# A change to a kernel

A Trainium2 kernel in raw Bass. Each change is traced through the code before it is run; then its result is given, and at the end why.

## The inputs

From the reference program:

~~~python
kernel_name = 'mk_lm_tower_d1_tok_ids1024_r4_8096b7'
~~~

The reference program's inputs, by name, type and shape:

~~~text
x: int32 [32, 128]
L0_tok_emb_W: float32 [256, 64]
L0_tok_emb_b: float32 [256]
L0_tok_Wq: float32 [256, 256]
L0_tok_bq: float32 [256]
L0_tok_Wk: float32 [256, 256]
L0_tok_bk: float32 [256]
L0_tok_Wv: float32 [256, 256]
L0_tok_bv: float32 [256]
L0_tok_Wo: float32 [256, 256]
L0_tok_bo: float32 [256]
L0_attn_Wq: float32 [256, 256]
L0_attn_Wk: float32 [256, 256]
L0_attn_Wv: float32 [256, 256]
L0_attn_Wbeta: float32 [256, 16]
L0_attn_Wg: float32 [256, 256]
L0_attn_Wout: float32 [256, 256]
L0_attn_ln_g: float32 [256]
L0_attn_ln_b: float32 [256]
L0_ffn_gate_w: float32 [32, 256]
L0_ffn_gate_b: float32 [32]
L0_ffn_w1: float32 [32, 257, 1024]
L0_ffn_w2: float32 [32, 1025, 256]
~~~

## The kernel

This version passes the check below. Parts that the changes do not touch are left out, as marked.

~~~python
import concourse.bass as bass
from concourse import mybir
from contextlib import ExitStack
F32 = mybir.dt.float32
I32 = mybir.dt.int32
ALU = mybir.AluOpType
ACT = mybir.ActivationFunctionType
AX = mybir.AxisListType
P = 128
B, T = 32, 128
E, C = 256, 64
H, D = 16, 16
X, HID, TOPK = 32, 1024, 8
KT = E // P
PAIRS = B // 2
HP = H // 2
GB = P // H
QB = P // X
# ... lines 19 to 24 stand in the diff
class Chain:
    def __init__(self, eng, sem):
        self.eng, self.sem, self.base, self.k, self.i, self.per, self.first = eng, sem, 0, 0, None, 0, 0
    def value(self):
        if self.i is None:
            return self.base + self.k
        return self.i * self.per + (self.base + self.k - self.first * self.per)
    def link(self, ins):
        self.k += 1
        ins.then_inc(self.sem, 1)
        self.eng.wait_ge(self.sem, self.value())
    def enter(self, i, per, first=0):
        self.base, self.k, self.i, self.per, self.first = self.base + self.k, 0, i, per, first
    def leave(self, end):
        assert self.k == self.per, (self.k, self.per)
        self.base, self.k, self.i = self.base + (end - self.first) * self.per, 0, None
def tower(nc, a, out):
    with ExitStack() as life:
        sems = {}
        fresh = []
        def sem(name):
            assert name not in sems, name
            sems[name] = life.enter_context(nc.semaphore(name))
            if "chain" not in name:
                fresh.append(sems[name])
            return sems[name]
        def sb(ctx, name, shape, dt=F32, side=None):
            return ctx.enter_context(nc.sbuf_tensor(name, shape, dt, **({"side": side} if side else {})))
        def pb(ctx, name, width):
            return ctx.enter_context(nc.psum_tensor(name, [P, width], F32))
        def start(sp):
# ... lines 56 to 62 stand in the diff
        m["mhalf"] = sb(life, "mhalf", [P, PAIRS])
        for name, shape in (("w_out", [P, KT, E]), ("ln_gb", [P, 2, KT]), ("gb", [P, 1])):
            m[name] = sb(life, name, shape)
        tables = life.enter_context(ExitStack())
        m["h_tab"] = sb(tables, "h_tab", [P, PAIRS, E], side="right")
        m["g_tab"] = sb(tables, "g_tab", [P, PAIRS, E], side="right")
        m["onehot"] = sb(tables, "onehot", [P, PAIRS, T], side="right")
        m["ao"] = [sb(tables, f"ao{i}", [P, QB, KT, T], side="right") for i in range(2)]
        m["sel"] = sb(tables, "sel", [P, 4, 32], side="right")
        for name, shape in (("cnt", [P, PAIRS]), ("stats6", [P, PAIRS, 6]), ("same_half", [P, P]), ("gw", [X, E])):
            m[name] = sb(tables, name, shape, side="right")
        held = life.enter_context(ExitStack())
        m["w_all"] = sb(held, "w_all", [P, KT, NPROJ])
        with ExitStack() as front:
# ... lines 77 to 81 left out
        with ExitStack() as front:
            recurrent_inputs(nc, a, m, sem, lambda n, s, d=F32: sb(front, n, s, d))
        with ExitStack() as mid:
            recurrence(nc, a, m, sem, lambda n, s, d=F32: sb(mid, n, s, d), lambda n, w: pb(mid, n, w))
        held.close()
        for name, shape in (("h2", [P, B, E]), ("picked", [P, QUADS, T]), ("merged", [P, KT, X, B]),
                            ("b1_sb", [X, HID]), ("b2_sb", [X, E])):
            m[name] = sb(life, name, shape)
        weights = life.enter_context(ExitStack())
        m["w1_sb"] = [sb(weights, "w1_sb0", [P, QB, KT, HID])]
        m["w2_sb"] = [sb(weights, "w2_sb0", [P, QB, HT, E])]
        with ExitStack() as mid:
            def replace_tables():
                tables.close()
# ... lines 96 to 105 stand in the diff
    ch.link(nc.vector.tensor_tensor(var, six[:, :, 2], six[:, :, 5], ALU.add))
    nc.vector.scalar_tensor_tensor(tmp, tmp, 0.25, tmp, ALU.mult, ALU.mult)
    nc.vector.tensor_scalar(mean, mean, 0.5, None, ALU.mult)
    ch.link(nc.vector.tensor_scalar(var, var, 1.0 / E, eps, ALU.mult, ALU.add))
    return nc.vector.tensor_tensor(var, var, tmp, ALU.add)
def inverse_root(nc, ch, x, y, t):
    ch.link(nc.vector.tensor_scalar(t.bitcast(I32), x.bitcast(I32), 1, None, ALU.logical_shift_right))
    ch.link(nc.vector.tensor_scalar(y.bitcast(I32), t.bitcast(I32), -1.0, float(0x5F3759DF), ALU.mult, ALU.add))
    for _ in range(3):
        ch.link(nc.vector.scalar_tensor_tensor(t, y, -0.5, y, ALU.mult, ALU.mult))
        ch.link(nc.vector.tensor_tensor(t, t, x, ALU.mult))
        ch.link(nc.vector.scalar_tensor_tensor(y, t, 1.5, y, ALU.add, ALU.mult))
def bcast_rows(vec, parts=P):
    return vec.partition_broadcast(parts)
def token_attention(nc, a, m, sem, sb):
    ident, onehot, h_tab = m["ident"], m["onehot"], m["h_tab"]
# ... lines 122 to 127 left out
    tok = sb("tok", [P, PAIRS, T], I32)
# ... lines 129 to 144 left out
    with ExitStack() as ctx:
        ps = [ctx.enter_context(nc.psum_tensor(f"s_ps{i}", [P, 512], F32)) for i in range(8)]
        block = ctx.enter_context(nc.Block())
        ld_w = [sem(f"ld_w{n}") for n in range(4)]
        ld_e, ld_bq, ld_bv, ld_x = (sem(n) for n in ("ld_e", "ld_bq", "ld_bv", "ld_x"))
# ... lines 150 to 156 stand in the diff
                w = ("L0_tok_Wq", "L0_tok_Wk", "L0_tok_Wv", "L0_tok_Wo")[n]
                sp.dma_start(w_nat[:, n], a[w].rearrange("(k p) i -> p k i", p=P)).then_inc(ld_w[n], 16)
            for n in range(2):
                weights(n)
            for s in range(2):
                src = a["x"].rearrange("(r s) t -> s r t", s=2)[s]
                sp.dma_start(tok[s * C:(s + 1) * C], src.partition_broadcast(C)).then_inc(ld_x, 16)
            for n in range(2, 4):
                weights(n)
            m["start"](sp)
        @block.scalar
        def _(act):
            act.dma_start(emb_w[:], a["L0_tok_emb_W"].rearrange("(k p) c -> p k c", p=P)).then_inc(ld_e, 16)
            act.dma_start(emb_bc[:], a["L0_tok_emb_b"].rearrange("(k p) -> p k", p=P), allow_slow_non_contiguous=True).then_inc(ld_e, 16)
            act.dma_start(bqk[:, 0], a["L0_tok_bq"].rearrange("(k p) -> p k", p=P), allow_slow_non_contiguous=True).then_inc(ld_bq, 16)
            act.dma_start(bqk[:, 1], a["L0_tok_bk"].rearrange("(k p) -> p k", p=P), allow_slow_non_contiguous=True).then_inc(ld_bq, 16)
            act.dma_start(bv_b[:], bcast_rows(a["L0_tok_bv"])).then_inc(ld_bv, 16)
            act.dma_start(bo_b[:], bcast_rows(a["L0_tok_bo"])).then_inc(ld_bv, 16)
            nc.scalar.preload_act_table(ACT.Ln)
            def copy_weights(n):
                act.wait_ge(w_tp, START + n + 1)
                nc.scalar.copy(w_t[:, n], ps[n][:].rearrange("p (k o) -> p k o", k=KT)).then_inc(w_cp, 1)
            for n in range(2):
                copy_weights(n)
            act.wait_ge(c1_ok, START + 1)
            nc.scalar.activation(cnt1[:], cnt1[:], ACT.Ln).then_inc(ln_ok, 1)
            for n in range(2, 4):
                copy_weights(n)
            act.wait_ge(ln_ok, START + 1)
            nc.scalar.preload_act_table(ACT.Exp)
            for k in range(2):
                act.wait_ge(c_mm, START + k + 1)
                nc.scalar.copy(logc[:, k * PAIRS // 2:(k + 1) * PAIRS // 2], ps[6 + k][:].rearrange("p (r c) -> p r c", c=C))
            for k in range(KT):
                act.wait_ge(s_mm, START + k + 1)
# ... lines 192 to 198 stand in the diff
            for s in range(2):
                pch.link(nc.gpsimd.iota(cid[s * C:(s + 1) * C], pattern=[[0, 1]], base=0, channel_multiplier=1,
                                        allow_small_or_imprecise_dtypes=True))
            pch.link(nc.gpsimd.memset(m["mhalf"][:], -0.5))
            for s in range(2):
                pch.link(nc.gpsimd.memset(row_half[s * C:(s + 1) * C, s:s + 1], 1.0))
                pch.link(nc.gpsimd.memset(row_half[s * C:(s + 1) * C, 1 - s:2 - s], 0.0))
            pch.link(nc.gpsimd.memset(col_head[:], 1.0))
            pch.link(nc.gpsimd.affine_select(out=col_head[:], in_=col_head[:], compare_op=ALU.is_ge, fill=0.0,
                                             base=0, pattern=[[-D, GB]], channel_multiplier=1))
            pch.link(nc.gpsimd.affine_select(out=col_head[:], in_=col_head[:], compare_op=ALU.is_ge, fill=0.0,
                                             base=D - 1, pattern=[[D, GB]], channel_multiplier=-1))
            pch.link(nc.gpsimd.memset(same_half[:], 0.0))
            for s in range(2):
                pch.link(nc.gpsimd.memset(same_half[s * C:(s + 1) * C, s * C:(s + 1) * C], 1.0))
            nc.gpsimd.tensor_tensor(ident64[:], ident[:, 0:C], ident[:, C:P], ALU.add).then_inc(masks, 1)
            pch.link(nc.gpsimd.memset(m["sel"][:], 0.0))
            for q in range(4):
# ... lines 217 to 223 stand in the diff
                    last = nc.vector.tensor_scalar(emb_t[:, k, s * C:(s + 1) * C], emb_w[:, k], emb_bc[:, k:k + 1],
                                                   None, ALU.add)
            last.then_inc(emb_ok, 1)
# ... lines 227 to 229 left out
            ch.link(nc.vector.reduce_sum(cnt[:], onehot[:], AX.X))
# ... lines 231 to 233 left out
            ch.link(nc.vector.scalar_tensor_tensor(cnt1[:], absent[:], BIG, cnt1[:], ALU.mult, ALU.add))
# ... lines 235 to 238 left out
            for k in range(KT):
                last = nc.vector.tensor_scalar(q_t[:, k], ps[4][:, k * P:(k + 1) * P], bqk[:, 0, k:k + 1],
                                               float(D) ** -0.5, ALU.add, ALU.mult)
            last.then_inc(q_ok, 1)
            for k in range(KT):
                ch.link(nc.vector.tensor_scalar(k_t[:, k], ps[4][:, 2 * P + k * C:2 * P + (k + 1) * C],
                                                bqk[:, 1, k:k + 1], None, ALU.add))
# ... lines 246 to 250 left out
            ch.link(nc.vector.tensor_tensor(v_tab[:], ps[5][:, 0:E], bv_b[:], ALU.add))
# ... lines 252 to 254 left out
            ch.link(nc.vector.tensor_tensor(base[:], ps[5][:, E:2 * E], bo_b[:], ALU.add))
        @block.tensor
        def _(pe):
# ... lines 258 to 297 left out
    with ExitStack() as ctx:
        def sbx(n, s):
            return ctx.enter_context(nc.sbuf_tensor(n, s, F32))
# ... lines 301 to 312 left out
        ps_t = ctx.enter_context(nc.psum_tensor("ps_t", [P, HP * P], F32))
# ... lines 314 to 316 left out
        block = ctx.enter_context(nc.Block())
# ... lines 318 to 323 left out
        TURNS = PAIRS // 2
# ... lines 325 to 333 left out
        def run(eng, work, enter=None, leave=None):
# ... lines 335 to 343 left out
            for _ in prefix:
# ... lines 345 to 348 left out
        def _(sp):
            m["start"](sp)
            w_all = m["w_all"]
            for n, w in enumerate(("L0_attn_Wq", "L0_attn_Wk", "L0_attn_Wv", "L0_attn_Wg")):
                sp.dma_start(w_all[:, :, n * E:(n + 1) * E], a[w].rearrange("(k p) o -> p k o", p=P)).then_inc(ld_a, 16)
            sp.dma_start(w_all[:, :, 4 * E:], a["L0_attn_Wbeta"].rearrange("(k p) o -> p k o", p=P)).then_inc(ld_a, 16)
        @block.gpsimd
        def _(pool):
            def logits(i, s):
                pool.wait_ge(ex_ok[s], START + i)
                nc.gpsimd.tensor_tensor(logit[s][:], score[:],
                                        logc[:, bass.ds(2 * i + s, 1)].broadcast_to([P, H, C]), ALU.add)\
                    .then_inc(sc_ok[s], 1)
            def partial_sums(i, s):
                p = prob[s][:].rearrange("p (h c) -> p h c", c=C)
                pool.wait_ge(ex_ok[s], START + i + 1)
                pool.wait_ge(rd_ok[s], START + i)
                nc.gpsimd.tensor_tensor(half[s][:], p[:, :, 0:C // 2], p[:, :, C // 2:], ALU.add).then_inc(hf_ok[s], 1)
                pool.wait_ge(hf_ok[s], START + i + 1)
                nc.gpsimd.tensor_tensor(quarter[s][:], half[s][:, :, 0:C // 4], half[s][:, :, C // 4:], ALU.add)\
                    .then_inc(dn_ok[s], 1)
            def work(p0, p1, p2, p3):
                if p0:
                    logits(*p0)
                if p1:
                    partial_sums(*p1)
# ... lines 375 to 381 stand in the diff
                ch.link(nc.vector.reduce_max(top, logit[s][:], AX.X))
                nc.vector.tensor_tensor(logit[s][:], logit[s][:], top.unsqueeze(2).broadcast_to([P, H, C]),
                                        ALU.subtract).then_inc(lg_ok[s], 1)
            def denominators(i, s):
                dve.wait_ge(dn_ok[s], START + i + 1)
                dve.wait_ge(rr_ok[s], START + i)
                ch.link(nc.vector.reduce_sum(den[s][:], quarter[s][:], AX.X))
# ... lines 389 to 395 left out
            def output(i, s):
                dve.wait_ge(y_mm[s], START + i + 1)
                dve.wait_ge(h_ok[s], START + i)
                nc.vector.tensor_tensor(yrow[s][:], ps_y[s][:, 0:E], base[:], ALU.add).then_inc(y_ok[s], 1)
                dve.wait_ge(y_ok[s], START + i + 1)
                ch.link(nc.vector.bn_stats(bn[s][:], yrow[s][:]))
                nc.vector.tensor_copy(stats6[:, bass.ds(2 * i + s, 1)], bn[s][:].unsqueeze(1))
            def work(p0, p1, p2, p3):
# ... lines 404 to 409 left out
                if p3:
                    output(*p3)
            run(nc.vector, work, lambda t: ch.enter(t, 6, 2), lambda: ch.leave(TURNS))
        @block.scalar
        def _(act):
# ... lines 415 to 420 left out
            def copy_prob(i, s):
                act.wait_ge(pt_mm[s], START + i + 1)
                act.wait_ge(cx_mm[s], START + i)
                nc.scalar.copy(prob_t[s][:].rearrange("p g c -> p (g c)"), ps_t[:]).then_inc(pt_ok[s], 1)
# ... lines 425 to 432 left out
            def keep_row(i, s):
                act.wait_ge(y_ok[s], START + i + 1)
                nc.scalar.copy(h_tab[:, bass.ds(2 * i + s, 1)], yrow[s][:].unsqueeze(1)).then_inc(h_ok[s], 1)
# ... lines 436 to 448 left out
        def _(pe):
# ... lines 450 to 491 left out
IB = 4
UT = 2 * IB * T
def recurrent_inputs(nc, a, m, sem, sb):
    ident, h_tab, g_tab = m["ident"], m["h_tab"], m["g_tab"]
# ... lines 496 to 507 left out
    with ExitStack() as ctx:
        def sbx(n, s):
            return ctx.enter_context(nc.sbuf_tensor(n, s, F32))
# ... lines 511 to 513 left out
        ps = [ctx.enter_context(nc.psum_tensor(f"st_ps{i}", [P, 512], F32)) for i in range(2)]
        ps_x = [ctx.enter_context(nc.psum_tensor(f"ps_x{i}", [P, 512], F32)) for i in range(2)]
        ps_qk = [ctx.enter_context(nc.psum_tensor(f"ps_qk{i}", [P, 2 * E], F32)) for i in range(2)]
        ps_vg = [ctx.enter_context(nc.psum_tensor(f"ps_vg{i}", [P, 2 * E], F32)) for i in range(2)]
        block = ctx.enter_context(nc.Block())
# ... lines 519 to 523 left out
        TURNS = PAIRS // 2
        @block.sync
        def _(sp):
# ... lines 527 to 533 stand in the diff
            nc.vector.tensor_tensor(wm[:, 0], wn[:], mean_r, ALU.mult).then_inc(w_ok, 1)
            dve.wait_ge(sum_mm, START + 1)
            ch.link(nc.vector.tensor_tensor(dm[:], mean_r, ps[0][:, 0:PAIRS], ALU.subtract))
            ch.link(nc.vector.tensor_tensor(ex2[:], dm[:], dm[:], ALU.mult))
            ch.link(nc.vector.tensor_tensor(ex2[:], ex2[:], var_r, ALU.add))
            nc.vector.tensor_tensor(wm[:, 1], wn[:], ex2[:], ALU.mult).then_inc(w_ok, 1)
            nc.vector.tensor_copy(mean_b[:], ps[0][:, 0:PAIRS])
            dve.wait_ge(sum_mm, START + 2)
            ch.link(nc.vector.tensor_scalar(varb[:, 0], ps[1][:, 0:PAIRS], EPS, None, ALU.add))
            ch.link(nc.vector.scalar_tensor_tensor(varb[:, 1], varb[:, 0], EPS, var_r, ALU.mult, ALU.add))
# ... lines 544 to 547 left out
            def rows(i, s):
                r = 2 * i + s
                dve.wait_ge(xt_mm[s], START + i)
                nc.vector.tensor_scalar(x1[s][:].unsqueeze(1), h_tab[:, bass.ds(r, 1)], mean_row[:, bass.ds(r, 1)],
                                        rstd[:, 1, bass.ds(r, 1)], ALU.subtract, ALU.mult).then_inc(x_ok[s], 1)
            def values(i, s):
                r = 2 * i + s
                dve.wait_ge(sg_ok[s], START + i + 1)
                nc.vector.tensor_tensor(tab[:, bass.ds(r, 1), 3].rearrange("p o (h d) -> p (o h) d", d=D),
                                        ps_vg[s][:, 0:E].rearrange("p (h d) -> p h d", d=D),
                                        beta[:, bass.ds(r, 1)].rearrange("p o h -> p (o h)").unsqueeze(2).broadcast_to([P, H, D]), ALU.mult)
                nc.vector.tensor_tensor(g_tab[:, bass.ds(r, 1)], ps_vg[s][:, E:].unsqueeze(1), sig[s][:].unsqueeze(1),
                                        ALU.mult).then_inc(vg_free[s], 1)
            def norms(i):
                for s in range(2):
                    dve.wait_ge(raw_ok[s], START + i + 1)
                nc.vector.reduce_sum(norm2[:].rearrange("p s h -> p (s h)"), sq[:].rearrange("p s h d -> p (s h) d"),
                                     AX.X).then_inc(rd_ok, 1)
# ... lines 566 to 588 left out
        def _(act):
# ... lines 590 to 623 left out
        def _(pe):
            for n in range(2):
                pe.wait_ge(w_ok, START + n + 1)
                nc.tensor.matmul(ps[n][:, 0:PAIRS], same_half[:], wm[:, n], start=True, stop=True).then_inc(sum_mm, 1)
# ... lines 628 to 680 left out
        self.k, self.block = n // 4 % 2, n % 4
        self.first = n % UN == 0
def recurrence(nc, a, m, sem, sb, pb):
    ident, onehot, tab, sel, rec_out = m["ident"], m["onehot"], m["tab"], m["sel"], m["rec_out"]
# ... lines 685 to 697 left out
    TURNS = PAIRS // 2
    with ExitStack() as ctx:
        block = ctx.enter_context(nc.Block())
# ... lines 701 to 707 left out
        def _(sp):
            m["start"](sp)
            dst = rec_out.rearrange("(i b r) (k m j) t -> i r k j m b t", b=2, r=2, k=KT, j=IB)
            def store(i, w):
                v = 4 * i + w
                sp.wait_ge(oe_ok, START + v + 1)
                for ii in range(IB):
                    sp.dma_start(dst[bass.ds(i, 1), w // 2, w % 2, ii].rearrange("o m b t -> (o m) b t"),
                                 osb[w % 2][32 * ii:32 * ii + 32]).then_inc(o_st[w % 2], 16)
            load_output_constants(sp, a, m, o_w)
            for q in range(2):
                for w in range(4):
                    store(q, w)
                for k in range(KT):
                    sp.wait_ge(o_st[k], START + 64 * 2 * (q + 1))
                load_quad(sp, m, q)
            with nc.sync.Fori(2, TURNS - 1) as i:
                for w in range(4):
                    store(i, w)
            for w in range(3):
                store(TURNS - 1, w)
            m["last_store"] = lambda: store(TURNS - 1, 3)
        @block.gpsimd
        def _(pool):
            def readout(i, n):
                x = Unit(i, n)
                pool.wait_ge(sc_ok, START + x.u + 1)
                pool.wait_ge(sm_ok, START + x.u - 1)
                if x.first:
                    pool.wait_ge(q_ok, START + x.pair + 1)
                nc.gpsimd.tensor_tensor(read[n % 2][:], state[n % 4][:].rearrange("p (b i t) -> p b i t", b=2, i=IB),
                                        q_pos[x.s][:, :, x.k].unsqueeze(2).broadcast_to([P, 2, IB, T]), ALU.mult)\
                    .then_inc(rd_ok, 1)
            def late_updates(i, n):
                x = Unit(i, n)
                pool.wait_ge(u_mm, START + x.u - 4)
                k_feat = tab[:, bass.ds(x.pair, 1), 1, x.k * P:(x.k + 1) * P].rearrange("p o c -> p (o c)")
                out, feat = table_views(m, utab, x, 1, 1)
                nc.gpsimd.tensor_tensor(out, feat, k_feat.rearrange("p (h j) -> p h j", j=D).unsqueeze(1)
                                        .broadcast_to([P, D // 2, HB, D]), ALU.mult).then_inc(t_pool, 1)
            def turn(i, last=False):
                for n in range(2 * UN):
                    readout(i, n)
                    if n % 4 == 1 and not (last and n > 2 * UN - 4):
                        late_updates(i, n + 3)
            late_updates(0, 0)
            with nc.gpsimd.Fori(0, TURNS - 1) as i:
                turn(i)
            turn(TURNS - 1, last=True)
        @block.scalar
        def _(act):
            def statics(i, n):
# ... lines 760 to 764 left out
                nc.scalar.copy(q_st[x.s][:].unsqueeze(1), tab[:, bass.ds(x.pair, 1), 0]).then_inc(st_ok, 1)
# ... lines 766 to 785 left out
            def mirror(i, n):
                x = Unit(i, n)
                act.wait_ge(t_dve, START + 3 * x.v + 1)
                rows = xtab[x.k][:].rearrange("p i (h j) -> p i h j", j=D)
                nc.scalar.copy(rows[:, D // 2:, :, 0:D // 2],
                               rows[:, 0:D // 2, :, D // 2:].rearrange("p j h i -> p i h j")).then_inc(t_act, 1)
# ... lines 792 to 808 left out
            with nc.scalar.Fori(1, TURNS - 1) as i:
                turn(i)
            turn(TURNS - 1, last=True)
# ... lines 812 to 818 stand in the diff
                dve.wait_ge(k_ok, START + x.pair + 1)
                dve.wait_ge(u_mm if which else x_mm, START + x.u - 4)
                out, feat = table_views(m, utab if which else xtab, x, which, half)
                cols = slice(half * D // 2, D)
                nc.vector.tensor_tensor(out[:, :, :, cols], feat[:, :, :, cols],
                                        ps_k[:, x.k * P:(x.k + 1) * P].rearrange("p (h j) -> p h j", j=D)[:, :, cols]
                                        .unsqueeze(1).broadcast_to([P, D // 2, HB, D - cols.start]), ALU.mult)\
                    .then_inc(t_dve, 1)
            def scan(i, n):
# ... lines 828 to 831 left out
                nc.vector.tensor_tensor_scan(state[n % 4][:], fac[n % 2][:], ps_u[n % 2][:], 0.0, ALU.mult, ALU.add)\
# ... lines 833 to 838 left out
            for f in fac:
                ch.link(nc.vector.memset(f[:].rearrange("p (n t) -> p n t", t=T)[:, :, 0], 0.0))
# ... lines 841 to 846 left out
            with nc.vector.Fori(0, TURNS - 1) as i:
                turn(i)
            turn(TURNS - 1, last=True)
        @block.tensor
        def _(pe):
# ... lines 852 to 857 left out
            def expand(dst, col, stationary, pos):
                last = None
                for b in range(2):
                    rows = slice(b * C, (b + 1) * C)
# ... lines 862 to 930 left out
def table_views(m, dst, x, which, half):
    rows = slice(half * D // 2, (half + 1) * D // 2)
# ... lines 933 to 935 left out
def load_output_constants(eng, a, m, done):
    eng.dma_start(m["w_out"][:], a["L0_attn_Wout"].rearrange("(k p) o -> p k o", p=P)).then_inc(done, 16)
# ... lines 938 to 940 left out
    eng.dma_start(m["gw"][:], a["L0_ffn_gate_w"]).then_inc(done, 16)
    for j in range(QB):
        eng.dma_start(m["gb"][j * X:(j + 1) * X], a["L0_ffn_gate_b"].unsqueeze(1)).then_inc(done, 16)
# ... lines 944 to 946 left out
def recurrent_outputs(nc, a, m, sem, sb, replace_tables):
    ident, onehot, h_tab, g_tab, mhalf, ao = m["ident"], m["onehot"], m["h_tab"], m["g_tab"], m["mhalf"], m["ao"]
    h2, picked, merged = m["h2"], m["picked"], m["merged"]
# ... lines 950 to 958 left out
    y_t = [sb(f"y_t{i}", [P, 2, KT, 2, T]) for i in range(2)]
    x2 = [sb(f"x2_{i}", [P, QB, E]) for i in range(2)]
    x2_t = sb("x2_t", [P, KT, QB, T])
    lg = sb("lg_q", [P, T])
# ... lines 963 to 965 left out
    pr = sb("pr", [P, T])
    top8 = sb("top8", [P, TOPK])
    rep = sb("rep", [P, T])
    pm_t = sb("pm_t", [P, P])
    msb = sb("msb", [P, E])
    with ExitStack() as ctx:
        ps_a = ctx.enter_context(nc.psum_tensor("pq_a", [P, QB, E], F32))
        ps_z = ctx.enter_context(nc.psum_tensor("pq_z", [P, KT, QB, T], F32))
        ps_h = ctx.enter_context(nc.psum_tensor("pq_h", [P, 2, 512], F32))
        ps_l = ctx.enter_context(nc.psum_tensor("pq_l", [P, 512], F32))
        ps_m = ctx.enter_context(nc.psum_tensor("pq_m", [P, 512], F32))
# ... lines 977 to 979 left out
        (o_gwt, o_gwt_ok, o_at, o_bn, o_pow, o_zn, o_zt, o_ev, o_gt, o_y, o_h, o_hc, o_bn2, o_pow2, o_x, o_xt, o_xtok,
         o_lg, o_nm, o_ex, o_pm, o_pt, o_ptok, o_mm, o_mmc, o_mt, o_mc) = (sem(n) for n in names)
        w1_ld, w2_ld = ([[sem(f"{n}{s}{h}") for h in range(2)] for s in range(2)] for n in ("w1_ld", "w2_ld"))
# ... lines 983 to 989 stand in the diff
        def sync_program(sp, tail):
            m["start"](sp)
# ... lines 992 to 1011 left out
            for q in range(5, QUADS):
                load(q)
        def gpsimd_program(pool, tail):
            def first_root(q):
                pool.wait_ge(o_bn, START + q + 1)
                pool.wait_ge(o_zn, START + q)
                pch.link(nc.gpsimd.tensor_tensor(rs[:, 0], ve[:, 0], mhalf[:, 0:QB], ALU.pow))
# ... lines 1019 to 1028 left out
        def scalar_program(act, tail):
# ... lines 1030 to 1084 left out
            if not tail:
                nc.scalar.preload_act_table(ACT.Exp)
                act.wait_ge(o_gwt, START + 1)
                nc.scalar.copy(gw_t[:], ps_l[:, 0:KT * X].rearrange("p (k x) -> p k x", k=KT)).then_inc(o_gwt_ok, 1)
                act.wait_ge(o_w, START + 16 * 8)
            each_step(tail, work)
        def vector_program(dve, tail):
# ... lines 1092 to 1098 left out
            def input_statistics(q):
# ... lines 1100 to 1103 left out
                nc.vector.tensor_scalar(ve[:, 0], mv[:, 0, :, 1], EPS, None, ALU.add).then_inc(o_bn, 1)
            def h2_statistics(q):
                dve.wait_ge(o_hc, START + q + 1)
                statistics(h2[:, QB * q:QB * (q + 1)], 1)
                nc.vector.tensor_scalar(ve[:, 1], mv[:, 1, :, 1], EPS, None, ALU.add).then_inc(o_bn2, 1)
# ... lines 1109 to 1120 left out
            def softmax_input(q):
                dve.wait_ge(o_lg, START + q + 1)
                ch.link(nc.vector.tensor_scalar(lg[:], ps_l[:, 0:T], gb[:, 0:1], None, ALU.add))
                nc.vector.tensor_reduce(nmx[:], lg[:], AX.X, ALU.max, negate=True).then_inc(o_nm, 1)
            def pick(q):
# ... lines 1126 to 1132 left out
                nc.vector.scalar_tensor_tensor(picked[:, q], rep[:], 0.0, pr[:], ALU.is_lt, ALU.mult).then_inc(o_pm, 1)
# ... lines 1134 to 1149 left out
        def tensor_program(pe, tail):
# ... lines 1151 to 1169 left out
            def transpose_x2(q):
                pe.wait_ge(o_x, START + q + 1)
                pe.wait_ge(o_ev, START + min(q + 3, QUADS))
# ... lines 1173 to 1176 left out
            def project(q, half):
                if half == 0:
                    pe.wait_ge(o_y, START + q + 1)
                cols = slice(half * E, (half + 1) * E)
# ... lines 1181 to 1183 left out
                for s in range(2):
                    rows = slice(s * C, (s + 1) * C)
# ... lines 1186 to 1197 left out
            def gates(q):
                pe.wait_ge(o_hc, START + q)
                for k in range(KT):
                    for pp in range(2):
                        for s in range(2):
                            rows = slice(s * C, (s + 1) * C)
                            at = (2 * k + pp) * T
# ... lines 1205 to 1214 left out
            def transpose_picks(q):
                pe.wait_ge(o_pm, START + q + 1)
                pe.wait_ge(o_mc, START + q)
                nc.tensor.transpose(ps_m[:, 0:P], picked[:, q], ident[:]).then_inc(o_pt, 1)
# ... lines 1219 to 1241 left out
            if not tail:
                pe.wait_ge(o_w, START + 16 * 8)
                for k in range(KT):
                    last = nc.tensor.transpose(ps_l[:, k * X:(k + 1) * X], gw[:, k * P:(k + 1) * P], ident[0:X, 0:X])
                last.then_inc(o_gwt, 1)
            each_step(tail, work)
        for tail in (False, True):
            if tail:
                replace_tables()
            with nc.Block() as block:
                @block.sync
                def _(sp):
                    sync_program(sp, tail)
                @block.scalar
                def _(act):
                    scalar_program(act, tail)
                @block.gpsimd
                def _(pool):
                    gpsimd_program(pool, tail)
                @block.vector
                def _(dve):
                    vector_program(dve, tail)
                @block.tensor
                def _(pe):
                    tensor_program(pe, tail)
def load_bias(eng, a, m, done):
    eng.dma_start(m["b1_sb"][:], a["L0_ffn_w1"][:, E]).then_inc(done, 16)
    eng.dma_start(m["b2_sb"][:], a["L0_ffn_w2"][:, HID]).then_inc(done, 16)
def load_w1(eng, a, x, h, dst, done):
    eng.dma_start(dst[:, :, h],
                  a["L0_ffn_w1"][bass.ds(x, QB), 0:E].rearrange("x (p k) n -> k p x n", k=KT)[h]).then_inc(done[h], 16)
def load_w2(eng, a, x, h, dst, done):
    half = slice(h * HT // 2, (h + 1) * HT // 2)
# ... lines 1275 to 1296 stand in the diff
            def operands(i, s):
                q = 2 * i + s
                act.wait_ge(l2[s], START + 2 * i)
                nc.scalar.copy(mq[s][:], merged[:, :, bass.ds(QB * q, QB)])
                nc.scalar.copy(sel[s][:], ident[0:X, bass.ds(QB * q, QB)].unsqueeze(2)
                               .broadcast_to([X, QB, B])).then_inc(mq_ok, 1)
# ... lines 1303 to 1309 stand in the diff
                for s in range(2):
                    hidden(i, s)
# ... lines 1312 to 1330 stand in the diff
                    load_w1(sp, a, QB * (2 * i + s), h, w1[s], w1_ld[s])
            def second_weights(i, s):
# ... lines 1333 to 1339 stand in the diff
                second_weights(i, 0)
                first_weights(i + 1, 0)
                second_weights(i, 1)
# ... lines 1343 to 1356 stand in the diff
                    for h in range(2):
                        dve.wait_ge(ht, START + 4 * i + 2 * s + h + 1)
                        half = slice(h * HT // 2, (h + 1) * HT // 2)
                        nc.vector.tensor_copy(h_t[:, half], ps_t[:, half]).then_inc(htok, 1)
# ... lines 1361 to 1366 stand in the diff
                pe.wait_ge(mq_ok, START + 2 * i + s + 1)
                pe.wait_ge(gl, START + 2 * i + s - 1)
                for n in range(2):
                    cols = slice(n * 512, (n + 1) * 512)
                    nc.tensor.matmul(ps_1[s][:, cols], sel[s][:].rearrange("x j b -> x (j b)"), b1[:, cols],
                                     start=True, stop=False, skip_group_check=True)
                for k in range(KT):
                    pe.wait_ge(w1_ld[s][k], START + 16 * i + 16)
                    for n in range(2):
                        cols = slice(n * 512, (n + 1) * 512)
                        for j in range(QB):
                            last = nc.tensor.matmul(ps_1[s][j * B:(j + 1) * B, cols], mq[s][:, k, j],
                                                    w1[s][:, j, k, cols], start=False, stop=k == KT - 1,
                                                    skip_group_check=True)
                    last.then_inc(l1[s], 1)
            def transpose_hidden(i, s):
                pe.wait_ge(gl, START + 2 * i + s + 1)
                pe.wait_ge(htok, START + 4 * i + 2 * s)
                for h in range(2):
                    for n in range(h * HT // 2, (h + 1) * HT // 2):
                        last = nc.tensor.transpose(ps_t[:, n], hg[:].rearrange("q (p n) -> q n p", n=HT)[:, n], ident[:])
                    last.then_inc(ht, 1)
            def second_layer(i, s):
                pe.wait_ge(eo_ok, START + 2 * i + s)
                nc.tensor.matmul(ps_2[s][:, 0:E], sel[s][:].rearrange("x j b -> x (j b)"), b2[:],
                                 start=True, stop=False, skip_group_check=True)
                for n in range(HT):
                    if n % (HT // 2) == 0:
                        pe.wait_ge(w2_ld[s][n // (HT // 2)], START + 16 * i + 16)
                        pe.wait_ge(htok, START + 4 * i + 2 * s + n // (HT // 2) + 1)
                    for j in range(QB):
                        last = nc.tensor.matmul(ps_2[s][j * B:(j + 1) * B, 0:E], h_t[:, n, j * B:(j + 1) * B],
# ... lines 1399 to 1407 stand in the diff
                first_layer(i, 0)
                transpose_hidden(i - 1, 1)
                second_layer(i - 1, 1)
                first_layer(i, 1)
                transpose_hidden(i, 0)
# ... lines 1413 to 1453 stand in the diff
        "L0_ffn_w1", "L0_ffn_w2"]
def kernel(**inputs):
    import numpy as _np
# ... lines 1457 to 1465 left out
    out = nc.dram_tensor("out_dram", (B, T, E), _mybir.dt.float32, kind="ExternalOutput").ap()
# ... lines 1467 to 1469 left out
~~~

## The check

Each version is built for the chip and then run in the instruction-level simulator with its race detector on. The run must end, and the outputs must be finite and agree with the reference within bounds. A version can fail by a data race, a semaphore race, a deadlock, NaN or inf, wrong values, a read of memory that it has not written, or a refusal by the build. The simulator fills memory that was never written with NaN and refuses most reads of bytes that still belong to an earlier tile.

## Change 1, to the kernel above

~~~diff
--- before.py
+++ after.py
@@ -19,6 +19,7 @@
 QUADS = B // QB
 NPROJ = 4 * E + H
 HT = HID // P
+LAST = X - QB
 EPS = 1e-5
 BIG = 1e30
 START = 16
@@ -56,7 +57,7 @@
             for s in fresh:
                 sp.sem_inc(s, START)
             fresh.clear()
-        m = {"start": start}
+        m = {"start": start, "vch": Chain(nc.vector, sem("v_chain")), "pch": Chain(nc.gpsimd, sem("p_chain"))}
         m["rec_out"] = nc.dram_tensor("rec_out", [B, E, T], F32, kind="Internal").ap()
         m["exp_out"] = nc.dram_tensor("exp_out", [X, B, E], F32, kind="Internal").ap()
         m["ident"] = sb(life, "ident", [P, P])
@@ -96,10 +97,8 @@
                 m["w1_sb"].append(sb(weights, "w1_sb1", [P, QB, KT, HID], side="right"))
                 m["w2_sb"].append(sb(weights, "w2_sb1", [P, QB, HT, E], side="right"))
             recurrent_outputs(nc, a, m, sem, lambda n, s, d=F32: sb(mid, n, s, d), replace_tables)
-        m["oq"] = sb(life, "oq", [P, QUADS, E])
         with ExitStack() as last:
-            experts(nc, a, m, sem, lambda n, s, d=F32: sb(last, n, s, d))
-        combine(nc, m, sem, out)
+            experts(nc, a, m, sem, lambda n, s, d=F32: sb(last, n, s, d), out)
 def row_statistics(nc, ch, six, mean, var, tmp, eps):
     nc.vector.tensor_tensor(tmp, six[:, :, 1], six[:, :, 4], ALU.subtract)
     nc.vector.tensor_tensor(mean, six[:, :, 1], six[:, :, 4], ALU.add)
@@ -150,7 +149,6 @@
         masks, w_tp, w_cp = sem("masks"), sem("w_tp"), sem("w_cp")
         emb_ok, q_mm, q_ok, k_ok = (sem(n) for n in ("emb_ok", "q_mm", "q_ok", "k_ok"))
         s_mm, e_tp, c_dg, c_mm, c1_ok, ln_ok = (sem(n) for n in ("s_mm", "e_tp", "c_dg", "c_mm", "c1_ok", "ln_ok"))
-        vch = sem("v_chain0")
         @block.sync
         def _(sp):
             def weights(n):
@@ -192,7 +190,7 @@
                 nc.scalar.copy(score[:, k * GB:(k + 1) * GB], ps[k][:].rearrange("p (h c) -> p h c", c=C))
         @block.gpsimd
         def _(pool):
-            pch = Chain(pool, sem("p_chain0"))
+            pch = m["pch"]
             pch.link(nc.gpsimd.memset(ident[:], 0.0))
             pch.link(nc.gpsimd.affine_select(out=ident[:], in_=ident[:], compare_op=ALU.not_equal, fill=1.0,
                                              base=0, pattern=[[-1, P]], channel_multiplier=1))
@@ -217,7 +215,7 @@
                 pch.link(nc.gpsimd.tensor_copy(m["sel"][:, q].rearrange("p (h q) -> p h q", q=4)[:, :, q], col_head[:]))
         @block.vector
         def _(dve):
-            ch = Chain(dve, vch)
+            ch = m["vch"]
             dve.wait_ge(ld_e, START + 32)
             for k in range(KT):
                 for s in range(2):
@@ -375,7 +373,7 @@
             run(nc.gpsimd, work)
         @block.vector
         def _(dve):
-            ch = Chain(dve, sem("v_chain1"))
+            ch = m["vch"]
             def softmax_input(i, s):
                 top = ps_top[:, s * H:(s + 1) * H]
                 dve.wait_ge(sc_ok[s], START + i + 1)
@@ -527,7 +525,7 @@
             m["start"](sp)
         @block.vector
         def _(dve):
-            ch = Chain(dve, sem("v_chain3"))
+            ch = m["vch"]
             mean_r, var_r = mean_row[:], var_row[:]
             nc.vector.tensor_scalar(wn[:], cnt[:], 1.0 / T, None, ALU.mult)
             ch.link(row_statistics(nc, ch, stats6[:], mean_r, var_r, dm[:], 0.0))
@@ -812,7 +810,7 @@
             outputs(TURNS - 1, 2 * UN - 4)
         @block.vector
         def _(dve):
-            ch = Chain(dve, sem("v_chain4"))
+            ch = m["vch"]
             def tables(i, n, piece):
                 x = Unit(i, n)
                 which, half = ((0, 0), (1, 0), (0, 1))[piece]
@@ -983,7 +981,7 @@
         o_ld, o_w, o_st = m["o_ld"], m["o_w"], m["o_st"]
         wbias = sem("wbias")
         m["w1_ld"], m["w2_ld"], m["wbias"] = w1_ld, w2_ld, wbias
-        pch, ch = Chain(nc.gpsimd, sem("p_chain1")), Chain(nc.vector, sem("v_chain5"))
+        pch, ch = m["pch"], m["vch"]
         def each_step(tail, work):
             for t in range(QUADS - 1, QUADS + 2) if tail else range(-3, QUADS - 1):
                 work(t, lambda q: 0 <= q < QUADS)
@@ -1275,22 +1273,40 @@
     eng.dma_start(dst[:, :, half].rearrange("p x n e -> p x (n e)"),
                   a["L0_ffn_w2"][bass.ds(x, QB), 0:HID].rearrange("x (p h n) e -> h p x (n e)", h=2, n=HT // 2)[h])\
         .then_inc(done[h], 16)
-def experts(nc, a, m, sem, sb):
-    ident, merged, exp_out, oq = m["ident"], m["merged"], m["exp_out"], m["oq"]
+def experts(nc, a, m, sem, sb, out):
+    ident, merged, exp_out, h2, picked = m["ident"], m["merged"], m["exp_out"], m["h2"], m["picked"]
     w1, w2, b1, b2, w1_ld, w2_ld = m["w1_sb"], m["w2_sb"], m["b1_sb"], m["b2_sb"], m["w1_ld"], m["w2_ld"]
     mq = [sb(f"mq{s}", [P, KT, QB, B]) for s in range(2)]
     sel = [sb(f"sel{s}", [X, QB, B]) for s in range(2)]
     hg = sb("hg", [P, HID])
     h_t = sb("h_t", [P, HT, P])
     eo = sb("eo", [P, 2, E])
+    oq = sb("oq", [P, QUADS, E])
+    last_rows = sb("last_rows", [P, E])
+    last_picks = sb("last_picks", [P, QUADS, T])
+    strip = sb("strip", [P, LAST + X])
     with ExitStack() as ctx:
-        ps_1 = [ctx.enter_context(nc.psum_tensor(f"ps_1{s}", [P, HID], F32)) for s in range(2)]
-        ps_t = ctx.enter_context(nc.psum_tensor("ps_ht", [P, HT, P], F32))
-        ps_2 = [ctx.enter_context(nc.psum_tensor(f"ps_2{s}", [P, 512], F32)) for s in range(2)]
+        ps = ctx.enter_context(nc.psum_tensor("ps_e", [P, 8, 512], F32))
+        ps_1 = [ps[:, 2 * s:2 * s + 2].rearrange("p n c -> p (n c)") for s in range(2)]
+        ps_t = ps[:, 4:6].rearrange("p n (h q) -> p (n h) q", q=P)
+        ps_2 = [ps[:, 6 + s] for s in range(2)]
+        ps_q = [ps[:, 4 * s:4 * s + 4] for s in range(2)]
+        ps_p = ps[:, 4, 0:E]
         block = ctx.enter_context(nc.Block())
         mq_ok, gl, ht, htok, eo_ok = (sem(n) for n in ("mq_ok", "gl", "ht", "htok", "eo_ok"))
-        l1, l2, eo_st, f_ld = ([sem(f"{n}{s}") for s in range(2)] for n in ("l1_", "l2_", "eo_st", "z_ld"))
-        m["f_ld"] = f_ld
+        l1, l2, eo_st, f_out = ([sem(f"{n}{s}") for s in range(2)] for n in ("l1_", "l2_", "eo_st", "z_out"))
+        sp_ok, lp_mm, lp_ok, lr_mm, lr_ok, f_ld, f_mm, f_add = (
+            sem(n) for n in ("sp_ok", "lp_mm", "lp_ok", "lr_mm", "lr_ok", "z_ld", "z_mm", "z_add"))
+        dst = out.rearrange("(q p s) t e -> q s t p e", s=2, p=2)
+        def store_rows(eng, s):
+            for q in range(QUADS):
+                eng.wait_ge(f_add, START + q + 1)
+                eng.dma_start(dst[q, s], h2[:, QB * q + 2 * s:QB * q + 2 * s + 2]).then_inc(f_out[s], 16)
+            eng.wait_ge(f_out[s], START + 16 * QUADS)
+        def store_results(eng, i, s):
+            q = 2 * i + s
+            eng.wait_ge(eo_ok, START + q + 1)
+            eng.dma_start(exp_out[bass.ds(QB * q, QB)].rearrange("x b e -> (x b) e"), eo[:, s]).then_inc(eo_st[s], 16)
         TURNS = X // QB // 2
         @block.scalar
         def _(act):
@@ -1303,7 +1319,7 @@
             def hidden(i, s):
                 act.wait_ge(l1[s], START + 2 * i + 2)
                 act.wait_ge(ht, START + 4 * i + 2 * s)
-                nc.scalar.activation(hg[:], ps_1[s][:], ACT.Gelu).then_inc(gl, 1)
+                nc.scalar.activation(hg[:], ps_1[s], ACT.Gelu).then_inc(gl, 1)
             operands(0, 0)
             operands(0, 1)
             with nc.scalar.Fori(0, TURNS - 1) as i:
@@ -1312,19 +1328,24 @@
                     operands(i + 1, s)
             for s in range(2):
                 hidden(TURNS - 1, s)
+            store_results(act, TURNS - 1, 0)
+            act.wait_ge(eo_st[0], START + 16 * TURNS)
+            act.wait_ge(eo_st[1], START + 16 * (TURNS - 1))
+            src = exp_out.rearrange("x (q j) e -> j x q e", j=QB)
+            for j in range(QB):
+                act.dma_start(oq[j * X:j * X + LAST], src[j, 0:LAST]).then_inc(f_ld, 16)
+            store_rows(act, 1)
+        @block.gpsimd
+        def _(pool):
+            pch = m["pch"]
+            cols = strip[:, LAST:X]
+            pch.link(nc.gpsimd.memset(strip[:], 0.0))
+            pch.link(nc.gpsimd.tensor_tensor(cols, ident[:, LAST:X], ident[:, X + LAST:2 * X], ALU.add))
+            pch.link(nc.gpsimd.tensor_tensor(cols, cols, ident[:, 2 * X + LAST:3 * X], ALU.add))
+            nc.gpsimd.tensor_tensor(cols, cols, ident[:, 3 * X + LAST:4 * X], ALU.add).then_inc(sp_ok, 1)
         @block.sync
         def _(sp):
             m["start"](sp)
-            def store(i, s):
-                q = 2 * i + s
-                sp.wait_ge(eo_ok, START + q + 1)
-                sp.dma_start(exp_out[bass.ds(QB * q, QB)].rearrange("x b e -> (x b) e"),
-                             eo[:, s]).then_inc(eo_st[s], 16)
-            def reload(h):
-                quads = slice(h * QUADS // 2, (h + 1) * QUADS // 2)
-                src = exp_out.rearrange("x (q j) e -> j x q e", j=QB)
-                for j in range(QB):
-                    sp.dma_start(oq[j * X:(j + 1) * X, quads], src[j][:, quads]).then_inc(f_ld[h], 16)
             def first_weights(i, s):
                 for h in range(2):
                     sp.wait_ge(l1[s], START + 2 * i - 1 + h)
@@ -1333,7 +1354,7 @@
                 for h in range(2):
                     sp.wait_ge(l2[s], START + 2 * i - 1 + h)
                     load_w2(sp, a, QB * (2 * i + s), h, w2[s], w2_ld[s])
-                store(i - 1, s)
+                store_results(sp, i - 1, s)
             first_weights(1, 0)
             with nc.sync.Fori(1, TURNS - 1) as i:
                 first_weights(i, 1)
@@ -1343,14 +1364,11 @@
             first_weights(TURNS - 1, 1)
             for s in range(2):
                 second_weights(TURNS - 1, s)
-            for s in range(2):
-                store(TURNS - 1, s)
-            for s in range(2):
-                sp.wait_ge(eo_st[s], START + 16 * TURNS)
-            for h in range(2):
-                reload(h)
+            store_rows(sp, 0)
         @block.vector
         def _(dve):
+            dve.wait_ge(lp_mm, START + 1)
+            nc.vector.tensor_copy(last_picks[:], ps_t).then_inc(lp_ok, 1)
             with nc.vector.Fori(0, TURNS) as i:
                 for s in range(2):
                     dve.wait_ge(l2[1 - s], START + 2 * i + 2 * s)
@@ -1361,6 +1379,12 @@
                     dve.wait_ge(l2[s], START + 2 * i + 2)
                     dve.wait_ge(eo_st[s], START + 16 * i)
                     nc.vector.tensor_copy(eo[:, s], ps_2[s][:, 0:E]).then_inc(eo_ok, 1)
+            dve.wait_ge(lr_mm, START + 1)
+            nc.vector.tensor_copy(last_rows[:], ps_p).then_inc(lr_ok, 1)
+            for q in range(QUADS):
+                dve.wait_ge(f_mm, START + q + 1)
+                rows = h2[:, QB * q:QB * (q + 1)]
+                nc.vector.tensor_tensor(rows, ps_q[q % 2][:, :, 0:E], rows, ALU.add).then_inc(f_add, 1)
         @block.tensor
         def _(pe):
             def first_layer(i, s):
@@ -1399,9 +1423,39 @@
                                                 w2[s][:, j, n], start=False, stop=n == HT - 1, skip_group_check=True)
                     if n % (HT // 2) == HT // 2 - 1:
                         last.then_inc(l2[s], 1)
+            def picks_of_last():
+                pe.wait_ge(sp_ok, START + 1)
+                for q in range(QUADS):
+                    at = LAST - QB * q
+                    for j in range(QB):
+                        rows = slice(j * X, (j + 1) * X)
+                        last = nc.tensor.matmul(ps_t[rows, q], strip[rows, at:at + X], picked[rows, q],
+                                                start=True, stop=True)
+                last.then_inc(lp_mm, 1)
+            def rows_of_last():
+                pe.wait_ge(eo_ok, START + 2 * TURNS)
+                for j in range(QB):
+                    last = nc.tensor.matmul(ps_p[j * X:(j + 1) * X],
+                                            ident[:].rearrange("p (x q j) -> p j q x", q=QUADS, j=QB)[:, j],
+                                            eo[:, 1], start=True, stop=True)
+                last.then_inc(lr_mm, 1)
+            def output(q):
+                pe.wait_ge(f_add, START + q - 1)
+                for j in range(QB):
+                    rows = slice(j * X, j * X + LAST)
+                    nc.tensor.matmul(ps_q[q % 2][:, j, 0:E], picked[rows, q], oq[rows, q], start=True, stop=False)
+                if q == 0:
+                    pe.wait_ge(lr_ok, START + 1)
+                for j in range(QB):
+                    rows = slice(j * X, (j + 1) * X)
+                    last = nc.tensor.matmul(ps_q[q % 2][:, j, 0:E], last_picks[rows, q], last_rows[rows],
+                                            start=False, stop=True)
+                last.then_inc(f_mm, 1)
             pe.wait_ge(m["wbias"], START + 32)
             first_layer(0, 0)
+            picks_of_last()
             first_layer(0, 1)
+            pe.wait_ge(lp_ok, START + 1)
             transpose_hidden(0, 0)
             second_layer(0, 0)
             with nc.tensor.Fori(1, TURNS) as i:
@@ -1413,41 +1467,10 @@
                 second_layer(i, 0)
             transpose_hidden(TURNS - 1, 1)
             second_layer(TURNS - 1, 1)
-def combine(nc, m, sem, out):
-    h2, picked, oq, f_ld = m["h2"], m["picked"], m["oq"], m["f_ld"]
-    with ExitStack() as ctx:
-        ps = [ctx.enter_context(nc.psum_tensor(f"ps_fo{s}", [P, QB, 512], F32)) for s in range(2)]
-        block = ctx.enter_context(nc.Block())
-        f_mm, f_add, f_out = sem("z_mm"), sem("z_add"), [sem(f"z_out{s}") for s in range(2)]
-        dst = out.rearrange("(q p s) t e -> q s t p e", s=2, p=2)
-        def stores(eng, s):
+            rows_of_last()
+            pe.wait_ge(f_ld, START + 16 * QB)
             for q in range(QUADS):
-                eng.wait_ge(f_add, START + q + 1)
-                eng.dma_start(dst[q, s], h2[:, QB * q + 2 * s:QB * q + 2 * s + 2]).then_inc(f_out[s], 16)
-            eng.wait_ge(f_out[s], START + 16 * QUADS)
-        @block.sync
-        def _(sp):
-            m["start"](sp)
-            stores(sp, 0)
-        @block.scalar
-        def _(act):
-            stores(act, 1)
-        @block.tensor
-        def _(pe):
-            for q in range(QUADS):
-                if q % (QUADS // 2) == 0:
-                    pe.wait_ge(f_ld[2 * q // QUADS], START + 16 * QB)
-                pe.wait_ge(f_add, START + q - 1)
-                for j in range(QB):
-                    rows = slice(j * X, (j + 1) * X)
-                    last = nc.tensor.matmul(ps[q % 2][:, j, 0:E], picked[rows, q], oq[rows, q], start=True, stop=True)
-                last.then_inc(f_mm, 1)
-        @block.vector
-        def _(dve):
-            for q in range(QUADS):
-                dve.wait_ge(f_mm, START + q + 1)
-                rows = h2[:, QB * q:QB * (q + 1)]
-                nc.vector.tensor_tensor(rows, ps[q % 2][:, :, 0:E], rows, ALU.add).then_inc(f_add, 1)
+                output(q)
 _INS = ["x", "L0_tok_emb_W", "L0_tok_emb_b", "L0_tok_Wq", "L0_tok_bq", "L0_tok_Wk", "L0_tok_bk", "L0_tok_Wv",
         "L0_tok_bv", "L0_tok_Wo", "L0_tok_bo", "L0_attn_Wq", "L0_attn_Wk", "L0_attn_Wv", "L0_attn_Wbeta",
         "L0_attn_Wg", "L0_attn_Wout", "L0_attn_ln_g", "L0_attn_ln_b", "L0_ffn_gate_w", "L0_ffn_gate_b",
~~~

### Trace

**Step 1. The hunks.**
- `LAST = X - QB` = 28.
- `v_chain` and `p_chain` become two shared Chains in `m`; the per-stage chains go (`vch`, `p_chain0/1`, `v_chain0/1/3/4/5`).
- `oq` moves into the experts' scope; `combine` is folded into `experts`.
- New SBUF: `last_rows`, `last_picks`, `strip`. PSUM becomes one `ps_e` [P,8,512] with views: `ps_1` banks 0-1 and 2-3, `ps_t` 4-5, `ps_2` 6 and 7, `ps_q` 0-3 and 4-7, `ps_p` in bank 4.
- New semaphores `sp_ok`, `lp_mm`, `lp_ok`, `lr_mm`, `lr_ok`; `f_ld` becomes single.
- The last stores of `eo` change: slot 0 from ACT, slot 1 none. ACT reloads `oq`; SP and ACT store `out`.
- Pool builds `strip`; DVE and PE gain head and tail work.

**Step 2. Shared chains.** Does a chain that no longer starts at 0 give wrong waits? `enter` sets `self.base + self.k`, and `value` is `i*per + base + k - first*per`. With base 50, per 6, first 2: at i=2, k=1 it is 51; at i=3 it is 57; `leave(4)` makes base 50+12=62, exactly the increments made. Name tests `"chain" not in name` keep both sems out of `fresh`, so they start at 0 like the old ones. Each chain is incremented and waited on by one engine. The loop in `recurrent_inputs` is left out; whether it ends in `leave` is not visible. The token stage's `run(...)` does pass `ch.leave(TURNS)`.

**Step 3. Space.** Weights 4 × 32768 = 131072. Held for life: ident 512, mhalf 64, w_out 2048, ln_gb 16, gb 4, h2 32768, picked 4096, merged 8192, b1 4096, b2 1024 = 52820. Experts: mq 2048, sel 1024, hg 4096, h_t 4096, eo 2048 = 13312; oq 8192, last_rows 1024, last_picks 4096, strip 240 = 13552. Sum 210756. The Trainium skill's SBUF page leaves about 208 KiB = 212992 after the descriptor scratch, so 2236 bytes remain, less small padding. `held` and `tables` are closed. PSUM is 8 × 2 KiB exactly, with no other PSUM tensor live. It fits.

**Step 4. `strip` and `picks_of_last`.** Columns 28:32 receive ident columns 28:32, 60:64, 92:96 and 124:128, so strip[p, 28+c] is 1 where p mod 32 is 28+c. The memset covers the rest, and each Pool step is linked before the next; the last raises `sp_ok`.
For q=0, `at`=28, slice 28:60 (width is 60, in bounds): output row c takes picked row 28+c. For q=3, `at`=16: column 28+c lands on row 12+c. For q=7, `at`=0: rows 28+c. So last_picks[32j+4q+c, q] = picked[32j+28+c, q], all other rows 0.
Does a row tile collide in a bank? Tile j reads partitions 32j and writes partitions 32j, so four row tiles write different quadrants of bank 4 or 5. The measured error is for one bank × quadrant from different row tiles; quadrants differ here. The quoted vendor guide is stricter about row tiles per bank, which leaves a small doubt about what the check models. Each matmul has start and stop, so clearing bits of a quadrant loses no open sum.

**Step 5. `ps_t` handover.** PE raises `lp_mm` after 32 matmuls, which complete in order. DVE waits START+1, copies [P,8,128], raises `lp_ok`. PE waits `lp_ok` before `transpose_hidden(0, 0)` rewrites banks 4-5. `first_layer(0,1)` uses banks 2-3. Can the DVE wait at the head deadlock? `lp_mm` needs `first_layer(0,0)` (weights, `mq_ok`; `gl` at START-1) and Pool; nothing there needs DVE. Closed.

**Step 6. `rows_of_last`.** TURNS = 4. PE waits `eo_ok` START+8, the last DVE copy, so `eo[:, 1]` holds experts 28-31 as row 32x+b. The ident view with x=4, q=8, j=4 has shape [128,8,4]; output row 4q+x selects column 32x+4q+j. Hence last_rows[32j+4q+x] = expert 28+x, batch 4q+j. The stationary operand has two free steps, partition dim intact, 32 columns, as an access pattern can carry. Bank 4's former reader is the `h_t` copy, waited through `htok` in `second_layer(3,1)`. Slot 1 is not rewritten. DVE copies, then `lr_ok`.

**Step 7. Exchange through DRAM.** SP's `store_results(sp, i-1, s)` runs for i=1,2 in the loop and 3 after it: three stores per slot, 48 counts. ACT adds the fourth for slot 0. ACT waits `eo_st[0]` START+64 and `eo_st[1]` START+48, both the full sums. Could the ACT store satisfy an older wait? It is issued after `eo_ok` START+7; that copy followed DVE's `eo_st[0]` wait START+48, so all earlier stores have landed. Experts 0-27 are then in DRAM, and `src[j, 0:LAST]` reads just those into rows 32j to 32j+27. Four DMAs give 64, which PE awaits whole as `START + 16 * QB`.

**Step 8. `output`.** The first matmul of j takes rows 32j..32j+27 (K=28) of `picked` and `oq`, bank j of the half, start=True. The second takes 32 rows of last_picks and last_rows in the same row tile and bank, start=False, so bits set by the first make it add. Four open groups lie in four banks. Only rows 4q+c of last_picks are nonzero, giving picked[32j+28+c] × expert 28+c at batch 4q+j: the missing terms, once each. No unwritten `oq` row is read.
Banks: `output(0)` writes 0-3; ACT's last Gelu read is covered by `gl` START+8 in `transpose_hidden(3,1)`. `output(1)` writes 4-7 after the `lr_ok` wait inside `output(0)` and after `eo_ok` 8 freed banks 6-7. For q=2 `f_add` START+1 means DVE has finished half 0; for q=7 START+6 covers q=5.

**Step 9. Tail.** DVE reads one PSUM operand plus h2, raises `f_add`; SP and ACT wait START+q+1 before storing disjoint `dst[q, s]`, and each waits its `f_out` to 128. ACT reaches this after `hidden(3,1)`, needing nothing from its own later work. All new sems are created before `m["start"](sp)` in this block, so START is added to each.

**Step 10. Weighing.** No fault survives. The riskiest new access is `output(1)` into banks 4-7 after `last_rows` is copied from bank 4; `pe.wait_ge(lr_ok, START + 1)` closes it. Remaining doubt lies in the thin SBUF margin, the diagonal row tiles and the unseen chain loop. The forecast is a pass.

Verdict before the run: it passes the check (chance of passing: 83 in 100).

### Result

The version was refused by the build.

~~~text
AssertionError: matmul: the stationary operand (lhsT) lowers to [[128, 128], [4, 8], [32, 4]], which must be a [K, M] pattern with exactly one free dimension (got 3 dims including the partition dim); slice or rearrange lhsT so its free dims merge (the compiler back end: "RHS AP can only have one free dimension")
  line 101, in tower: experts(nc, a, m, sem, lambda n, s, d=F32: sb(last, n, s, d), out)
  line 1388, in experts: @block.tensor
  line 1470, in _: rows_of_last()
  line 1438, in rows_of_last: last = nc.tensor.matmul(ps_p[j * X:(j + 1) * X],
~~~

## Trying a fix

The message names the `lhsT` of the matmul in `rows_of_last`: 128 partitions, then free dims [4, 8] and [32, 4]. They come from the added view "p (x q j) -> p j q x": output row 4q+x selects ident column 32x+4q+j, so q steps 4 and x steps 32. The inner step is the larger one, so the two cannot merge, and a stationary operand may have one free dimension. Step 6 wrongly accepted both. A repair needs 32 columns at one step. Row order 8x+q supplies it: the column is 4(8x+q)+j, step 4. `last_picks` must then use row 8c+q as well, so `strip` spaces its four ones by 8. This avoids a permuted identity and its buffer. The other added matmuls' stationary slices each have one free dimension.

~~~diff
--- before.py
+++ after.py
@@ -1285,5 +1285,5 @@
     last_rows = sb("last_rows", [P, E])
     last_picks = sb("last_picks", [P, QUADS, T])
-    strip = sb("strip", [P, LAST + X])
+    strip = sb("strip", [P, QUADS - 1 + X])
     with ExitStack() as ctx:
         ps = ctx.enter_context(nc.psum_tensor("ps_e", [P, 8, 512], F32))
@@ -1339,5 +1339,5 @@
         def _(pool):
             pch = m["pch"]
-            cols = strip[:, LAST:X]
+            cols = strip[:, QUADS - 1:].rearrange("p (c q) -> p c q", q=QUADS)[:, :, 0]
             pch.link(nc.gpsimd.memset(strip[:], 0.0))
             pch.link(nc.gpsimd.tensor_tensor(cols, ident[:, LAST:X], ident[:, X + LAST:2 * X], ALU.add))
@@ -1427,5 +1427,5 @@
                 pe.wait_ge(sp_ok, START + 1)
                 for q in range(QUADS):
-                    at = LAST - QB * q
+                    at = QUADS - 1 - q
                     for j in range(QB):
                         rows = slice(j * X, (j + 1) * X)
@@ -1437,5 +1437,5 @@
                 for j in range(QB):
                     last = nc.tensor.matmul(ps_p[j * X:(j + 1) * X],
-                                            ident[:].rearrange("p (x q j) -> p j q x", q=QUADS, j=QB)[:, j],
+                                            ident[:].rearrange("p (m j) -> p j m", j=QB)[:, j],
                                             eo[:, 1], start=True, stop=True)
                 last.then_inc(lr_mm, 1)
~~~

The ident view becomes 128 partitions by 32 columns of step 4. `strip` is 39 wide with ones at columns 7+8c; a slice from 7-q puts row 28+c on row 8c+q, and the rightmost slice (q=0) ends at 39. `last_rows` holds expert 28+x, batch 4q+j at row 8x+q, so the products agree. Space shrinks and semaphores are unchanged. `output` is still unbuilt, and the diagonal row tiles in banks 4 and 5 remain a doubt; a pass is likely. Chance of passing: 82 in 100.

The patched version passed the check.

The run confirms that the build accepts the new view and that the recut `strip`, `last_picks` and `last_rows` give agreeing outputs, with no race reported for the row tiles in banks 4 and 5; the patched version was not run on a chip. The patch cures the fault for the check. It adds no wait and gives up no part of the change. The four edited lines ran only together.

## Why change 1 failed

The rule comes from the builder's message, which also cites the compiler back end: the free dimensions of a stationary operand must merge into one. Two merge only when the outer step equals the inner step times the inner count; here 32 × 4 = 128 would be needed. Before the change, `combine` used `picked[rows, q]` as its stationary operand, one contiguous row, and the regrouping of `oq` was done by DMA.

On a chip. The build refuses this version, so no program exists and nothing reaches a chip.

The trace in hindsight. Step 6 went wrong. It wrote down the shape [128,8,4] and then went on to "two free steps, partition dim intact, 32 columns, as an access pattern can carry". It assumed that what a general engine operand can carry is also legal as weights.

The printed stationary slices whose layout is visible offered a comparison: `strip[rows, at:at + X]` and `picked[rows, q]` have one free dimension, and `sel[s][:].rearrange("x j b -> x (j b)")` is merged to one explicitly. The Trainium skill's TensorE page gives, among the conditions of fast weight load, a single step between a weight's columns; that load excludes fp32, the dtype of `ident`, so this is a hint rather than the rule.

Step 6's row arithmetic itself holds, and steps 4 and 8 used the same 4q+x order consistently; the patched version changes that order on both sides together. Step 10's "No fault survives" was false for the same reason; the doubts it ranked named space, row tiles and the chain, not this operand.

To carry over. When a change feeds a matmul's stationary operand from a sliced or rearranged view, write out its steps and counts and check that the free dimensions merge into one: outer step equal to inner step times inner count.
